# A change to a kernel

A Trainium2 kernel in raw Bass. Each change is traced through the code before it is run; then its result is given, and at the end why.

## The inputs

From the reference program:

~~~python
kernel_name = 'mk_conv_preact_d4_conv_nchw16_r4_77368a'
~~~

The reference program's inputs, by name, type and shape:

~~~text
x: float32 [8, 16, 128, 128]
L0_conv_w_experts: float32 [3, 16, 16, 3, 3]
L0_conv_bias: float32 [16]
L0_conv_fc_w: float32 [3, 16]
L0_conv_fc_b: float32 [3]
L1_conv_weight: float32 [16, 1, 3, 3]
L3_conv_w1: float32 [64, 128]
L3_conv_w2: float32 [64, 64]
L3_conv_w3: float32 [64, 64]
L3_conv_w4: float32 [64, 64]
L3_conv_w5: float32 [64, 64]
~~~

## The kernel

This version passes the check below. Parts that the changes do not touch are left out, as marked.

~~~python
from contextlib import ExitStack
import numpy as np
import concourse.bass as bass
from concourse import mybir
F32 = mybir.dt.float32
F32R = mybir.dt.float32r
ALU = mybir.AluOpType
ACT = mybir.ActivationFunctionType
AX = mybir.AxisListType
B, C, H, W = 8, 16, 128, 128
R = 8
K = H // R
P = R * C
N = K * W
Q = 4
KB = K // Q
CH = KB * W
EXPERTS = 3
HID = 64
M = P // 32
BOX = 17
RAD = BOX // 2
PITCH = W + BOX
EPS = 1e-5
WIN = 2 * R * C // 4
ORDER = (0, 2, 1, 3)
LAYERS = 4
CONSTS = {}
def _constants():
    r, c = np.divmod(np.arange(P), C)
    dr = r[None, :] - r[:, None]
    same = c[None, :] == c[:, None]
    row = np.arange(P) // C % 4
    o, oc = np.divmod(np.arange(2 * C), C)
    early = [("group", (c[None, :] // 2 == c[:, None] // 2) / (2 * R)),
             ("chan", same / R),
             ("neg_half", np.full((P, 1), -0.5)),
             ("tap_mask", np.stack([np.arange(2)[None, :] == row[:, None] - kh for kh in range(3)], 1)),
             ("ones", np.ones((P, P)))]
    channel = [("spread", np.arange(C)[:, None] == c[None, :])]
    late = [("ident", np.eye(P))]
    for kh in range(3):
        late.append((f"tap{kh}", (c[:, None] == oc[None, :]) & (row[:, None] == o[None, :] + kh)))
    late += [("box_above", same & (dr <= 0)), ("box_own", same), ("box_below", same & (dr >= 0))]
    f = np.arange(P) % HID
    late.append(("fold", (f // 32 * 8 + f % 8)[:, None] == np.arange(C)[None, :]))
    tables = []
    for n, parts in enumerate((early, channel, late)):
        at, cols = 0, []
# ... lines 50 to 57 left out
def build(nc, x, w_experts, conv_bias, fc_w, fc_b, w_depth, w1, w2, w3, w4, w5, con_early, con_channel, con_late, out):
    with ExitStack() as ctx:
        def sb(name, shape, dtype=F32):
            return ctx.enter_context(nc.sbuf_tensor(name, shape, dtype))
        def pb(name, shape):
            return ctx.enter_context(nc.psum_tensor(name, shape, F32))
        def sem(name):
            return ctx.enter_context(nc.semaphore(name))
        def const(name, rows=None):
            table, at, n = CONSTS[name]
            return tables[table][0:rows or tables[table].shape[0], at:at + n]
        xs = sb("xs", [P, B * N])
        y0 = sb("y0", [P, K, W + 2])
# ... lines 71 to 74 left out
        box_sum = sb("box_sum", [P, K + 2, PITCH])
        y3 = box_sum[:, 1:K + 1, 0:W + 2]
        near_sum = sb("near_sum", [P, K, W])
        stack = [sb(f"stack{m}", [P, K, W]) for m in range(M)]
        box_mat = sb("box_mat", [P, 3, P])
        u = sb("u", [P, M, CH])
        g = sb("g", [P, M, CH])
        g_last = sb("g_last", [P, M, CH])
        u_flat = u[:, :, :].rearrange("p m n -> p (m n)")
        g_flat = g[:, :, :].rearrange("p m n -> p (m n)")
        con0 = sb("con0", list(con_early.shape))
        NAT = 4 * P
        CHANNEL = con_channel.shape[1]
        LATE = con_late.shape[1]
        wc_in = u_flat[0:C, NAT + CHANNEL:NAT + CHANNEL + EXPERTS * C * 9].rearrange("c (n t) -> c n t", t=9)
        w1raw = g_flat[:, LATE:LATE + P]
        w5raw = g_flat[0:HID, LATE + P:LATE + 2 * P].rearrange("p (a b) -> p a b", b=HID)
        w1eff = g_flat[:, LATE + 2 * P:LATE + 2 * P + C]
        small = g_flat[:, LATE + 2 * P + C:]
        wd_in, bias_in, fcb_in = small[0:C, 0:9], small[0:C, 9:10], small[0:1, 10:10 + EXPERTS]
        tables = [con0[:, :], u_flat[0:C, NAT:NAT + CHANNEL], g_flat[:, 0:LATE]]
        wnat = u_flat[:, 0:NAT].rearrange("p (m n) -> p m n", n=P)
        wc = sb("wc", [P, EXPERTS, C, 9])
        wmix = sb("wmix", [P, 2, C * 9])
        t0 = sb("t0", [P, 3, 2 * C])
        tpart = sb("tpart", [P, 2, 3, 2 * C])
        wd = sb("wd", [P, 9])
        t1 = sb("t1", [P, 3, 2 * C])
        bias0 = sb("bias0", [P, 1])
        fcT = sb("fcT", [C, EXPERTS])
        fcb = sb("fcb", [P, EXPERTS])
        wT = sb("wT", [P, 4, P])
        w5T = sb("w5T", [P, 2, 32])
        bn = [sb(f"bn{k}", [P, Q, 6]) for k in range(4)]
        stat = sb("stat", [P, 4, 9])
        ms = [stat[:, k, 0:2] for k in range(4)]
        gs = [stat[:, k, 2:5] for k in range(4)]
        nv = [stat[:, k, 5:7] for k in range(4)]
        st = [stat[:, k, 7:9] for k in range(4)]
        pooled = sb("pooled", [C, 1])
        fcp = sb("fcp", [C, EXPERTS])
        logit = sb("logit", [P, EXPERTS])
        nmax = sb("nmax", [P, 1])
        ex = sb("ex", [P, EXPERTS + 1])
        route = sb("route", [P, EXPERTS])
        pz = pb("pz", [P, M, CH])
        pc = pb("pc", [P, 2, CH])
        po = pb("po", [P, CH])
        psm = pb("psm", [P, 512])
        s_early = sem("s_early")
        s_channel = sem("s_channel")
        s_late = sem("s_late")
        s_weights = sem("s_weights")
        x_loaded = sem("x_loaded")
        zeroed = sem("zeroed")
        setup_dve = sem("setup_dve")
        setup_pe = sem("setup_pe")
        setup_pool = sem("setup_pool")
# ... lines 133 to 147 left out
        win1_in = sem("win1_in")
        stack_in = [sem(f"stack_in{h}") for h in range(2)]
        conv_mm = [sem(f"conv_mm{k}") for k in range(3)]
        conv_evac = [sem(f"conv_evac{k}") for k in range(3)]
# ... lines 152 to 156 left out
        folded = sem("folded")
        z_mm = sem("z_mm")
        relu_done = sem("relu_done")
        clip_done = sem("clip_done")
        exp_done = sem("exp_done")
        g_written = sem("g_written")
        out_mm = sem("out_mm")
        out_evac = sem("out_evac")
        out_stored = sem("out_stored")
        xv = x.rearrange("b c (k r) w -> b r c k w", r=R)
        ov = out.rearrange("b c (k r) w -> b r c k w", r=R)
        def sample(i, j=None):
            if j is None:
                return xs[:, bass.ds(i * N, N)]
            return xs[:, bass.ds(i * N + j * CH, CH)]
        def blocks(t, j):
            return t[:, j * KB:(j + 1) * KB, :]
        def rows2(c):
            return y2[:, BOX:BOX + K * PITCH].rearrange("p (k w) -> p k w", w=PITCH)[:, c * KB:(c + 1) * KB, 0:W]
        def own_rows(t, c):
            return t[:, 1 + c * KB:1 + (c + 1) * KB, :]
        STAT = Q + 5
        NORM = 2
        ROUTE = 6
        MIX = 5
        SPREAD = 5
        WIN0 = 14 * 16
        WIN1 = 12 * 16
        LOAD = 16
        STACK = 10 * 16
        Y0 = 8
        def zn(j, q, l, m):
            return j * (Q * LAYERS * M) + (q * LAYERS + l) * M + m + 1
        def clips(j, q):
            return (1, 3) if isinstance(j, int) and (j == B - 1 or j == B - 2 and q == 0) else ()
        def carried(j, q):
            return isinstance(j, int) and j == B - 1 and q < Q - 1
        def steps(j, q, l, m, counted):
            n = sum(LAYERS * len(counted(i, p)) for i in range(j + 1) for p in range(Q) if (i, p) < (j, q))
            c = counted(j, q)
            return n + l * len(c) + c.index(m) + 1
        def clip_n(j, q, l, m):
            return steps(j, q, l, m, clips)
        def relu_n(j, q, l, m):
            if not isinstance(j, int):
                return zn(j, q, l, m)
            return steps(j, q, l, m, lambda i, p: [a for a in range(M) if a not in clips(i, p)])
        def elus(l):
            return g_last if l == LAYERS - 1 else g
        def pair_banks(i, k, n):
            return pz[:, 2:4, :] if isinstance(i, int) and (i, k, n) in ((0, 0, 1), (0, 1, 1), (1, 0, 1)) else pc
        def chunk_bank(i, c):
            if isinstance(i, int) and i == 0:
                return pz[:, c, :] if c < 2 else pc[:, c - 2, :]
            return pc[:, c % 2, :]
        def loaded(i):
            return LOAD if isinstance(i, int) and i == 0 else LOAD * (i + 2)
        def has(i):
            return not isinstance(i, int) or 0 <= i < B
        def part_before(t, p):
            if p:
                return t - 1, p - 1
            return None if isinstance(t, int) and t == 1 else (t - 2, Q - 1)
        def rounds(eng, one):
            one(1)
            with eng.Fori(2, B - 3) as t:
                one(t)
            for t in range(B - 3, B + 1):
                one(t)
        def spread(eng, i):
            eng.wait_ge(mix_step, i * MIX + MIX)
            if not (isinstance(i, int) and i == 0):
                eng.wait_ge(conv_mm[0], 2 * i)
            mixed = wmix[:, 0, :].rearrange("p (o a b) -> p a b o", a=3, b=3)
            mask = const("tap_mask").rearrange("p (a r) -> p a r", a=3)
            for kh in range(3):
                part = tpart[:, kh - 1, :, :] if kh else t0[:, :, :]
                eng.tensor_tensor(
                    part.rearrange("p b (r o) -> p b r o", o=C),
                    mixed[:, kh, :, :].unsqueeze(2).to_broadcast([P, 3, 2, C]),
                    mask[:, kh, :].unsqueeze(1).unsqueeze(3).to_broadcast([P, 3, 2, C]), ALU.mult).then_inc(spread_step, 1)
            eng.wait_ge(spread_step, i * SPREAD + 2)
            eng.tensor_tensor(t0[:, :, :], t0[:, :, :], tpart[:, 0, :, :], ALU.add).then_inc(spread_step, 1)
            eng.wait_ge(spread_step, i * SPREAD + 4)
            eng.tensor_tensor(t0[:, :, :], t0[:, :, :], tpart[:, 1, :, :], ALU.add).then_inc(spread_step, 1)
        def around(y, win, h, last):
            a, b = h * WIN, WIN - h * WIN
            lo, hi = h * K // 2, (h + 1) * K // 2
            first, end = max(lo, 1), min(hi, K - 1)
            if last:
                return [(win[1][b + 3 * C:b + 4 * C, lo:end], y[0:C, lo + 1:end + 1])]
            return [(win[0][b:b + WIN, lo:hi], y[C:5 * C, lo:hi]),
                    (win[1][a:a + WIN, lo:hi], y[3 * C:7 * C, lo:hi]),
                    (win[0][a + C:a + WIN, lo:hi], y[0:3 * C, lo:hi]),
                    (win[0][a:a + C, first:hi], y[7 * C:P, first - 1:hi - 1]),
                    (win[1][b:b + 3 * C, lo:hi], y[5 * C:P, lo:hi])]
        def windows0(eng, i, halves, last):
            for h in halves:
                eng.wait_ge(y0_written, Y0 * i + Y0 // 2 * (h + 1))
                for dst, rows in around(y0, win0, h, False):
                    eng.dma_start(dst, rows).then_inc(win0_in, 16)
                dst, rows = ((win0[1][3 * C:4 * C, K - 1:K], y0[6 * C:7 * C, K - 1:K]) if h else
                             (win0[0][0:C, 0:1], y0[C:2 * C, 0:1]))
                eng.dma_start(dst, rows).then_inc(win0_in, 16)
            if last:
                eng.wait_ge(y0_written, Y0 * i + Y0)
                for h in range(2):
                    for dst, rows in around(y0, win0, h, True):
                        eng.dma_start(dst, rows).then_inc(win0_in, 16)
        def windows1(eng, i, halves, last):
            for h in halves:
                eng.wait_ge(y1_written, 2 * i + h + 1)
                for dst, rows in around(y1, win1, h, False):
                    eng.dma_start(dst, rows).then_inc(win1_in, 16)
            if last:
                eng.wait_ge(y1_written, 2 * i + 2)
                for h in range(2):
                    for dst, rows in around(y1, win1, h, True):
                        eng.dma_start(dst, rows).then_inc(win1_in, 16)
        def stacks(eng, i, h):
            eng.wait_ge(near_rows, Q * i + 2 * h + 2)
            if not (isinstance(i, int) and i == 0):
                eng.nop(nofuse=True)
                eng.wait_ge(z_mm, zn(i - 1, 2 * h + 1, 0, M - 1))
                eng.nop(nofuse=True)
            lo, hi = h * K // 2, (h + 1) * K // 2
            up, down = max(lo, 1), max(lo - 1, 0)
            for m in range(M):
                a, b = max(2 * m - 1, 0), min(2 * m + 3, R)
                at = C * (a - 2 * m + 1)
                eng.dma_start(stack[m][at:at + C * (b - a), lo:hi], near_sum[C * a:C * b, lo:hi]).then_inc(stack_in[h], 16)
                eng.dma_start(stack[m][4 * C:6 * C, lo:hi], y3[2 * C * m:2 * C * m + 2 * C, lo:hi, 1:W + 1]).then_inc(stack_in[h], 16)
            eng.dma_start(stack[0][0:C, up:hi], near_sum[7 * C:P, up - 1:hi - 1]).then_inc(stack_in[h], 16)
            eng.dma_start(stack[3][3 * C:4 * C, down:hi - 1], near_sum[0:C, down + 1:hi]).then_inc(stack_in[h], 16)
        block = ctx.enter_context(nc.Block())
        @block.sync
        def _(sp):
            def load(i):
                sp.dma_start(xs[:, bass.ds(i * N, N)].rearrange("p (k w) -> p k w", w=W), xv[i]).then_inc(x_loaded, 16)
            def load_rows(i, first, end):
                sp.dma_start(xs[first * C:end * C, i * N:(i + 1) * N].rearrange("p (k w) -> p k w", w=W),
                             xv[i][first:end]).then_inc(x_loaded, 16)
            load(0)
            sp.dma_start(tables[0], con_early).then_inc(s_early, 16)
            def store(j):
                sp.wait_ge(out_evac, Q * j + Q)
                sp.dma_start(ov[j] if isinstance(j, int) else ov[bass.ds(j, 1)].rearrange("b r c k w -> (b r) c k w"),
                             xs[:, bass.ds(j * N, N)].rearrange("p (k w) -> p k w", w=W)).then_inc(out_stored, 16)
            def one(t):
                if has(t - 2):
                    store(t - 2)
                if has(t + 1):
                    sp.wait_ge(conv_mm[1], 2 * (t + 1))
                    sp.nop(nofuse=True)
                    windows1(sp, t + 1, range(2), True)
                first = isinstance(t, int) and t == 1
                if first:
                    sp.wait_ge(x_loaded, loaded(4))
                    load(5)
                if has(t + 2):
                    sp.wait_ge(conv_mm[0], 2 * (t + 2))
                    sp.nop(nofuse=True)
                    windows0(sp, t + 2, range(2), True)
                if has(t):
                    stacks(sp, t, 0)
                    stacks(sp, t, 1)
                if first:
                    sp.wait_ge(x_loaded, loaded(5))
                    load(6)
                    sp.wait_ge(x_loaded, loaded(6))
                    load(7)
            sp.wait_ge(x_loaded, LOAD)
            sp.dma_start(tables[2], con_late).then_inc(s_late, 16)
            load_rows(1, 0, R // 2)
            sp.wait_ge(zeroed, N_ZEROED)
            windows0(sp, 0, (0,), True)
            load_rows(1, R // 2, R)
            sp.wait_ge(x_loaded, LOAD * 3)
            load(2)
            windows1(sp, 0, (0,), True)
            sp.wait_ge(conv_mm[0], 2)
            windows0(sp, 1, (0,), True)
            sp.wait_ge(x_loaded, loaded(2))
            load(3)
            sp.wait_ge(conv_mm[0], 4)
            windows0(sp, 2, range(2), True)
            sp.wait_ge(conv_mm[1], 2)
            windows1(sp, 1, (0,), True)
            stacks(sp, 0, 0)
            sp.wait_ge(x_loaded, loaded(3))
            load(4)
            rounds(sp, one)
            store(B - 1)
            sp.wait_ge(out_stored, B * LOAD)
        @block.gpsimd
        def _(pool):
            pool.memset(wnat[:, :, :], 0.0).then_inc(zeroed, 1)
            pool.memset(w5T[:, :, :], 0.0).then_inc(zeroed, 1)
            pool.memset(win1[0][:, 0, :], 0.0).then_inc(zeroed, 1)
            pool.memset(win1[1][:, K - 1, :], 0.0).then_inc(zeroed, 1)
            for at in (0, W + 1):
                pool.memset(y1[:, :, at:at + 1], 0.0).then_inc(zeroed, 1)
            pool.memset(y2[:, :], 0.0).then_inc(zeroed, 1)
            pool.memset(box_sum[:, 0, :], 0.0).then_inc(zeroed, 1)
            pool.memset(box_sum[:, K + 1, :], 0.0).then_inc(zeroed, 1)
            pool.memset(stack[0][:, 0, :], 0.0).then_inc(zeroed, 1)
            pool.memset(stack[3][:, K - 1, :], 0.0).then_inc(zeroed, 1)
            pool.wait_ge(zeroed, N_ZEROED)
            pool.wait_ge(s_early, 16)
            def scales(i, k):
                pool.wait_ge(stat_step[k], i * STAT + STAT)
                if k < 2 and not (isinstance(i, int) and i == 0):
                    pool.wait_ge((y0_written, y1_written)[k], (Y0, 2)[k] * i)
                pool.tensor_tensor(st[k][:, 0:1], nv[k][:, 1:2], const("neg_half"), ALU.pow).then_inc(norm_step[k], 1)
                pool.wait_ge(norm_step[k], i * NORM + 1)
                pool.nop(nofuse=True)
                pool.tensor_scalar(st[k][:, 1:2], gs[k][:, 0:1], st[k][:, 0:1], -1.0, ALU.mult, ALU.mult).then_inc(norm_step[k], 1)
            def mix(i):
                n = MIX * i
                src = [wc[:, e, :, :].rearrange("p o t -> p (o t)") for e in range(EXPERTS)]
                pool.wait_ge(route_step, i * ROUTE + ROUTE)
                pool.nop(nofuse=True)
                pool.tensor_scalar(wmix[:, 0, :], src[0], route[:, 0:1], None, ALU.mult).then_inc(mix_step, 1)
                for e in range(1, EXPERTS):
                    if e > 1:
                        pool.wait_ge(mix_step, n + 2 * e - 1)
                        pool.nop(nofuse=True)
                    pool.tensor_scalar(wmix[:, 1, :], src[e], route[:, e:e + 1], None, ALU.mult).then_inc(mix_step, 1)
                    pool.wait_ge(mix_step, n + 2 * e)
                    pool.tensor_tensor(wmix[:, 0, :], wmix[:, 0, :], wmix[:, 1, :], ALU.add).then_inc(mix_step, 1)
            def normal2(i, c):
                if c == 0:
                    pool.wait_ge(norm_step[2], i * NORM + NORM)
                    pool.wait_ge(box_rows, Q * i)
                rows = rows2(c)
                one, two = (st[2][:, n:n + 1].unsqueeze(2).to_broadcast([P, KB, W]) for n in range(2))
                pool.tensor_tensor(rows, sample(i, c).rearrange("p (k w) -> p k w", w=W), one, ALU.mult).then_inc(y2_scaled, 1)
                pool.wait_ge(y2_scaled, Q * i + c + 1 - Q)
                pool.tensor_tensor(rows, rows, two, ALU.add).then_inc(y2_written, 1)
            def edges3(i):
                pool.wait_ge(conv_mm[2], Q * i + Q)
                pool.nop(nofuse=True)
                for at in (0, W + 1):
                    pool.memset(y3[:, :, at:at + 1], 0.0).then_inc(y3_edges, 1)
            def near_sums(i, c):
                if c == 0:
                    for h in range(2):
                        pool.wait_ge(stack_in[h], STACK * i)
                pool.wait_ge(y3_edges, 2 * i + 2)
                pool.wait_ge(y3_written, 2 * i + c // 2 + 1)
                y, o = blocks(y3, c), blocks(near_sum, c)
                pool.tensor_tensor(o, y[:, :, 0:W], y[:, :, 1:W + 1], ALU.add).then_inc(near_pairs_done, 1)
                pool.wait_ge(near_pairs_done, Q * i + c - 1)
                if isinstance(i, int) and i == 0 and c == 2:
                    pool.wait_ge(near_rows, 2)
                pool.tensor_tensor(o, o, y[:, :, 2:W + 2], ALU.add).then_inc(near_rows, 1)
            def one(t):
                if has(t + 1):
                    scales(t + 1, 1)
                if has(t + 2):
                    mix(t + 2)
                    spread(pool, t + 2)
                if has(t):
                    edges3(t)
                    scales(t, 3)
                    for c in range(Q):
                        near_sums(t, c)
                if has(t + 3):
                    scales(t + 3, 0)
                if has(t + 1):
                    scales(t + 1, 2)
                    for c in range(Q):
                        normal2(t + 1, c)
# ... lines 430 to 451 left out
        def _(act):
# ... lines 453 to 459 left out
            for p in range(2):
                act.dma_start(w1raw[p * HID:(p + 1) * HID, :], w1).then_inc(s_weights, 16)
                act.dma_start(w5raw[:, p, :], w5).then_inc(s_weights, 16)
            act.wait_ge(zeroed, 1)
            for p in range(2):
                for l, w in enumerate((w2, w3, w4)):
                    act.dma_start(wnat[p * HID:(p + 1) * HID, 1 + l, p * HID:(p + 1) * HID], w).then_inc(s_weights, 16)
            def normal0(i, c):
                if c == 0:
                    act.wait_ge(norm_step[0], i * NORM + NORM)
                    if not (isinstance(i, int) and i == 0):
                        act.wait_ge(win0_in, WIN0 * i)
                act.activation(blocks(y0, c)[:, :, 1:W + 1], sample(i, c).rearrange("p (k w) -> p k w", w=W), ACT.Identity,
                               bias=st[0][:, 1:2], scale=st[0][:, 0:1]).then_inc(y0_written, 1)
                if c % 2:
                    rows = slice((c - 1) * KB, (c + 1) * KB)
                    act.wait_ge(y0_written, Y0 * i + 2 * c)
                    act.copy(y0[:, rows, 0:1], y0[:, rows, 2:3]).then_inc(y0_written, 1)
                    act.copy(y0[:, rows, W + 1:W + 2], y0[:, rows, W - 1:W]).then_inc(y0_written, 1)
            def normal1(i, half):
                if half == 0:
                    act.wait_ge(norm_step[1], i * NORM + NORM)
                    if not (isinstance(i, int) and i == 0):
                        act.wait_ge(win1_in, WIN1 * i)
                rows = slice(half * K // 2, (half + 1) * K // 2)
                act.activation(y1[:, rows, 1:W + 1], sample(i).rearrange("p (k w) -> p k w", w=W)[:, rows, :], ACT.Abs,
                               bias=st[1][:, 1:2], scale=st[1][:, 0:1]).then_inc(y1_written, 1)
            def softmax_exp(i):
                act.wait_ge(route_step, i * ROUTE + 4)
                act.activation(ex[:, 0:EXPERTS], logit[:, :], ACT.Exp, bias=nmax[:, 0:1],
                               accum_out=ex[:, EXPERTS:EXPERTS + 1]).then_inc(route_exp, 1)
            def elu(j, q, l):
                def relu(m):
                    act.wait_ge(z_mm, zn(j, q, l, m))
                    act.activation(u[:, m, :], pz[:, m, :], ACT.Relu, scale=-1.0, bias=0.0).then_inc(relu_done, 1)
                def exp(m):
                    if m in clips(j, q):
                        act.wait_ge(clip_done, clip_n(j, q, l, m))
                        act.activation(u[:, m, :], u[:, m, :], ACT.Exp).then_inc(exp_done, 1)
                    else:
                        act.wait_ge(relu_done, relu_n(j, q, l, m))
                        act.activation(u[:, m, :], u[:, m, :], ACT.Exp, scale=-1.0).then_inc(exp_done, 1)
                if clips(j, q):
# ... lines 503 to 507 left out
                    exp(3)
                else:
                    relu(0)
                    for m in range(1, M):
# ... lines 512 to 514 left out
            def one(t):
                first = isinstance(t, int) and t == 1
                for p in range(4):
                    for l in range(LAYERS):
                        at = 4 * p + l
                        elu(t - 1, p, l)
                        if has(t + 1):
                            if at - first in (4, 5):
                                normal1(t + 1, at - first - 4)
                        if has(t + 2):
                            if at == 5 + first:
                                softmax_exp(t + 2)
                            if at in (6, 7, 8, 9):
                                normal0(t + 2, at - 6)
# ... lines 529 to 550 left out
        def _(pe):
            def group_sums(i, k, freed=None):
                pe.wait_ge(stat_step[k], i * STAT + Q + 2)
                if freed:
                    pe.wait_ge(stat_step[freed[1]], freed[0] * STAT + Q + 3)
                last = pe.matmul(psm[:, 16 * k:16 * k + 2], const("group"), ms[k][:, :], start=True, stop=True)
                if k == 0:
                    last = pe.matmul(psm[:, 2:3], const("chan"), ms[k][:, 0:1], start=True, stop=True)
                last.then_inc(sums_mm[k], 1)
            def logits(i):
                pe.wait_ge(route_step, i * ROUTE + 2)
                pe.matmul(psm[:, 8:8 + EXPERTS], const("ones", C), fcp[:, :], start=True, stop=True).then_inc(logits_mm, 1)
            def box_band(i, c, d):
                if d == 0:
# ... lines 565 to 568 left out
                    elif has(i + 1):
                        pe.wait_ge(conv_evac[0], Q * (i + 1) + c + 3)
                    else:
                        pe.wait_ge(conv_evac[1], Q * i + Q)
                    if isinstance(i, int) and i == 0 and c == 0:
# ... lines 574 to 581 left out
            def conv_taps(i, k, n, taps):
                if taps[0] == 0:
# ... lines 584 to 589 left out
                    elif k == 1:
                        if isinstance(i, int) and i == 0:
                            pe.wait_ge(setup_dve, SETUP_DVE)
                        else:
                            pe.wait_ge(conv_evac[2], Q * i)
                        pe.wait_ge(win1_in, WIN1 * i + WIN1)
                    else:
                        if not own:
                            pe.wait_ge(conv_evac[1], Q * i)
                        pe.wait_ge(spread_step, SPREAD * i + SPREAD)
                        pe.wait_ge(win0_in, WIN0 * i + WIN0)
                    pe.nop(nofuse=True)
                mat, win = (t1, win1) if k else (t0, win0)
                for kw in taps:
                    for m in range(4):
                        for h in range(2):
                            rows = slice((m + h) % 2 * WIN, (m + h) % 2 * WIN + WIN)
                            last = pe.matmul(pair_banks(i, k, n)[2 * C * m:2 * C * m + 2 * C, h, :], mat[rows, kw, :],
                                             blocks(win[m // 2], n + 2 * h)[rows, :, kw:kw + W], start=kw == 0, stop=kw == 2)
                if taps[-1] == 2:
                    last.then_inc(conv_mm[k], 1)
            def layer(j, q, l):
                top, bottom = slice(0, HID), slice(HID, P)
                for m in range(M):
                    if l == 0:
                        if q > 0:
                            pe.wait_ge(g_written, zn(j, q - 1, LAYERS - 1, m))
                        elif not (isinstance(j, int) and j == 0):
                            pe.wait_ge(g_written, zn(j - 1, Q - 1, LAYERS - 1, m))
                        if isinstance(j, int) and j == 0 and q == 0 and m % 2 == 0:
                            pe.wait_ge(conv_evac[2 - m], (2, 2 * Q)[m // 2])
                        if m == 0 and q < 2:
                            pe.wait_ge(stack_in[q], STACK * j + STACK)
                        pe.nop(nofuse=True)
                        pe.matmul(pz[:, m, :], wT[0:6 * C, 0, :], blocks(stack[m], q)[0:6 * C],
                                  start=True, stop=True).then_inc(z_mm, 1)
                    else:
                        pe.wait_ge(g_written, zn(j, q, l - 1, m))
                        pe.nop(nofuse=True)
                        for rows, to in ((top, bottom), (bottom, top)) if m % 2 else ((top, top), (bottom, bottom)):
                            last = pe.matmul(pz[to, m, :], wT[rows, l, rows], g[rows, m, :], start=True, stop=True)
                        last.then_inc(z_mm, 1)
            def last_layer(j, q):
                pe.wait_ge(g_written, zn(j, q, LAYERS - 1, M - 1))
                for m in range(M):
                    last = pe.matmul(po[32 * m:32 * m + 32, :], w5T[:, m % 2, :], elus(LAYERS - 1)[:, m, :],
                                     start=True, stop=True)
                last.then_inc(out_mm, 1)
            def one(t):
                first = isinstance(t, int) and t == 1
                for p in range(4):
                    for l in range(LAYERS):
                        at = 4 * p + l
                        layer(t - 1, p, l)
                        if l == 0 and part_before(t, p):
                            last_layer(*part_before(t, p))
                        if has(t):
                            if at == 2:
                                box_band(t, 0, 0)
                                box_band(t, 0, 1)
                            if at == 3:
                                box_band(t, 0, 2)
                                box_band(t, 1, 0)
                            if at == 4:
                                box_band(t, 1, 1)
                            if at == 5:
                                box_band(t, 1, 2)
                                box_band(t, 2, 0)
                            if at == 6:
                                box_band(t, 2, 1)
                                box_band(t, 2, 2)
                            if at == 7:
                                box_band(t, 3, 0)
                                box_band(t, 3, 1)
                            if at == 8:
                                box_band(t, 3, 2)
                        if has(t + 1):
                            if first and at < 2:
                                conv_taps(t + 1, 0, at, range(3))
                            elif at == 0:
                                conv_taps(t + 1, 0, 1, (2,))
                            if at == 9:
                                conv_taps(t + 1, 1, 0, (0, 1))
                            if at == 10:
                                conv_taps(t + 1, 1, 0, (2,))
                            if at == 11:
                                conv_taps(t + 1, 1, 1, (0, 1))
                            if at == 12:
                                conv_taps(t + 1, 1, 1, (2,))
                        if has(t + 2):
                            if at == 13:
                                conv_taps(t + 2, 0, 0, (0, 1))
                            if at == 14:
                                conv_taps(t + 2, 0, 0, (2,))
                            if at == 15:
                                conv_taps(t + 2, 0, 1, (0, 1))
                        if at == 3 + first and has(t + 1):
                            group_sums(t + 1, 1)
                        if at == 4 + first and has(t + 2):
                            logits(t + 2)
                        if at == 9 and has(t):
                            group_sums(t, 3)
                        if at == 10 and has(t + 3):
                            group_sums(t + 3, 0)
                        if at == 14 and has(t + 1):
                            group_sums(t + 1, 2)
            def spread_channels():
                pe.wait_ge(s_channel, 16 * N_CHANNEL_DMA)
                pe.matmul(pc[:, 0, 0:EXPERTS * C * 9], const("spread", C), wc_in[:, :, :].rearrange("c n t -> c (n t)"),
                          start=True, stop=True)
                pe.matmul(pc[:, 0, 500:509], const("spread", C), wd_in[:, :], start=True, stop=True)
                pe.matmul(pc[:, 0, 510:511], const("spread", C), bias_in[:, :], start=True, stop=True)
                pe.matmul(pc[:, 0, 440:440 + EXPERTS], const("ones", 1), fcb_in[:, :], start=True, stop=True).then_inc(setup_pe, 1)
# ... lines 703 to 706 left out
            pe.wait_ge(s_late, 16)
            pe.wait_ge(setup_dve, 3)
            for n in range(4):
                last = pe.transpose(pz[:, :, :].rearrange("p a n -> p (a n)")[:, n * P:(n + 1) * P], wnat[:, n, :], const("ident"))
            last.then_inc(setup_pe, 1)
            pe.matmul(po[:, 16:16 + C], w5raw[:, :, :].rearrange("k p c -> k (p c)"), const("fold", HID),
                      start=True, stop=True).then_inc(setup_pe, 1)
            conv_taps(0, 0, 0, range(3))
# ... lines 715 to 722 left out
            group_sums(0, 2)
            conv_taps(1, 0, 0, range(3))
            conv_taps(1, 0, 1, range(3))
            for c in range(Q):
                for d in range(3):
                    box_band(0, c, d)
                if c == 1:
                    group_sums(1, 1)
            group_sums(0, 3)
            group_sums(3, 0)
            conv_taps(1, 1, 0, range(3))
            conv_taps(1, 1, 1, range(3))
            group_sums(1, 2)
            rounds(pe, one)
            last_layer(B - 1, Q - 1)
        @block.vector
        def _(dve):
            def setup_natural():
                dve.wait_ge(s_weights, 16 * N_WEIGHT_DMA)
                dve.wait_ge(zeroed, 2)
                dve.tensor_reduce(w1eff[:, :], w1raw[:, :].rearrange("p (c e) -> p c e", e=8), AX.X, ALU.add).then_inc(setup_dve, 1)
                dve.wait_ge(setup_dve, 2)
                for p in range(2):
                    half = slice(p * HID, (p + 1) * HID)
                    for at in range(p * C, p * C + 3 * C, C):
                        dve.tensor_copy(wnat[half, 0, at:at + C], w1eff[half, :])
                    last = dve.tensor_scalar(wnat[half, 0, (4 + p) * C:(5 + p) * C], w1eff[half, :], -1.0, None, ALU.mult)
                last.then_inc(setup_dve, 1)
            def setup_channels():
                dve.wait_ge(setup_pe, 1)
                dve.tensor_copy(wc[:, :, :, :].rearrange("p n o t -> p (n o t)"), pc[:, 0, 0:EXPERTS * C * 9])
                dve.tensor_copy(wd[:, :], pc[:, 0, 500:509])
                dve.tensor_copy(bias0[:, :], pc[:, 0, 510:511])
                dve.tensor_copy(fcb[:, :], pc[:, 0, 440:440 + EXPERTS]).then_inc(setup_dve, 1)
            def setup_transposed():
                dve.wait_ge(setup_pe, 2)
                dve.tensor_copy(wT[:, :, :].rearrange("p m n -> p (m n)"), pz[:, 0, :]).then_inc(setup_dve, 1)
                dve.wait_ge(setup_pe, 3)
                for p in range(2):
                    for odd in range(2):
                        at = C * (p ^ odd)
                        last = dve.tensor_scalar(w5T[p * HID:(p + 1) * HID, odd, at:at + C], po[p * HID:(p + 1) * HID, 16:16 + C],
                                                 0.025, None, ALU.mult)
                    last.then_inc(setup_dve, 1)
            def setup_depthwise():
                dve.wait_ge(s_late, 16)
                for kh in range(3):
                    for kw in range(3):
                        if kh:
                            dve.wait_ge(setup_dve, 4 + 3 * kh + kw)
                            dve.scalar_tensor_tensor(out=t1[:, kw, :], in0=const(f"tap{kh}"), scalar=wd[:, 3 * kh + kw:3 * kh + kw + 1],
                                                     in1=t1[:, kw, :], op0=ALU.mult, op1=ALU.add).then_inc(setup_dve, 1)
                        else:
                            dve.tensor_scalar(t1[:, kw, :], const("tap0"), wd[:, kw:kw + 1], None, ALU.mult).then_inc(setup_dve, 1)
            def chunk_stats(i, k, c):
                if k == 0:
                    if c == 0:
                        dve.wait_ge(x_loaded, loaded(i))
                else:
                    dve.wait_ge(conv_evac[k - 1], Q * i + (ORDER.index(c) if k < 3 else c) + 1)
                dve.nop(nofuse=True)
                dve.bn_stats(bn[k][:, c, :], sample(i, c)).then_inc(stat_step[k], 1)
            def merge_stats(i, k):
                dve.wait_ge(stat_step[k], i * STAT + Q)
                dve.nop(nofuse=True)
                dve.bn_aggr(ms[k][:, :], bn[k][:, :, :].rearrange("p q s -> p (q s)")).then_inc(stat_step[k], 1)
                dve.wait_ge(stat_step[k], i * STAT + Q + 1)
                dve.scalar_tensor_tensor(out=ms[k][:, 1:2], in0=ms[k][:, 0:1], scalar=ms[k][:, 0:1], in1=ms[k][:, 1:2],
                                         op0=ALU.mult, op1=ALU.add).then_inc(stat_step[k], 1)
            def group_var(i, k):
                n = 3 if k == 0 else 2
                dve.wait_ge(sums_mm[k], i + 1)
                dve.tensor_copy(gs[k][:, 0:n], psm[:, 16 * k:16 * k + n]).then_inc(stat_step[k], 1)
                dve.wait_ge(stat_step[k], i * STAT + Q + 3)
                dve.scalar_tensor_tensor(out=nv[k][:, 0:1], in0=gs[k][:, 0:1], scalar=gs[k][:, 0:1], in1=gs[k][:, 1:2],
                                         op0=ALU.mult, op1=ALU.subtract).then_inc(stat_step[k], 1)
                dve.wait_ge(stat_step[k], i * STAT + Q + 4)
                dve.tensor_scalar(nv[k][:, 1:2], nv[k][:, 0:1], -1.0, EPS, ALU.mult, ALU.add).then_inc(stat_step[k], 1)
            def pool_features(i):
                dve.wait_ge(norm_step[0], i * NORM + NORM)
                dve.tensor_scalar(pooled[:, :], gs[0][0:C, 2:3], st[0][0:C, 0:1], st[0][0:C, 1:2], ALU.mult, ALU.add).then_inc(route_step, 1)
                dve.wait_ge(route_step, i * ROUTE + 1)
                dve.tensor_scalar(fcp[:, :], fcT[:, :], pooled[:, 0:1], None, ALU.mult).then_inc(route_step, 1)
            def softmax_in(i):
                dve.wait_ge(logits_mm, i + 1)
                dve.tensor_tensor(logit[:, :], psm[:, 8:8 + EXPERTS], fcb[:, :], ALU.add).then_inc(route_step, 1)
                dve.wait_ge(route_step, i * ROUTE + 3)
                dve.tensor_reduce(nmax[:, :], logit[:, :], AX.X, ALU.max, negate=True).then_inc(route_step, 1)
            def route_out(i):
                dve.wait_ge(route_exp, i + 1)
                dve.reciprocal(nmax[:, :], ex[:, EXPERTS:EXPERTS + 1]).then_inc(route_step, 1)
                dve.wait_ge(route_step, i * ROUTE + 5)
                dve.tensor_scalar(route[:, :], ex[:, 0:EXPERTS], nmax[:, 0:1], None, ALU.mult).then_inc(route_step, 1)
            def evacuate(i, k, c):
                if k < 2:
                    dve.wait_ge(conv_mm[k], 2 * i + c % 2 + 1)
                    o = pair_banks(i, k, c % 2)[:, c // 2, :]
                else:
                    dve.wait_ge(conv_mm[k], Q * i + c + 1)
                    o = chunk_bank(i, c)
# ... lines 823 to 825 left out
                elif k == 1:
                    ins = dve.tensor_tensor(sample(i, c), o, sample(i, c), ALU.add)
                else:
                    ins = dve.scalar_tensor_tensor(out=sample(i, c), in0=o, scalar=1.0 / (BOX * BOX), in1=sample(i, c),
                                                   op0=ALU.mult, op1=ALU.add)
                ins.then_inc(conv_evac[k], 1)
            def elu(j, q, l):
                def clip(m):
                    dve.wait_ge(z_mm, zn(j, q, l, m))
                    dve.tensor_scalar(u[:, m, :], pz[:, m, :], 0.0, None, ALU.min).then_inc(clip_done, 1)
                def join(l, m, q=q):
                    dve.wait_ge(exp_done, zn(j, q, l, m))
                    dve.scalar_tensor_tensor(out=elus(l)[:, m, :], in0=u[:, m, :], scalar=-1.0, in1=pz[:, m, :],
                                             op0=ALU.add, op1=ALU.max).then_inc(g_written, 1)
                if not clips(j, q):
# ... lines 841 to 845 left out
                elif q > 0 and carried(j, q - 1):
                    join(LAYERS - 1, 3, q - 1)
                clip(1)
                join(l, 0)
                join(l, 1)
                clip(3)
                join(l, 2)
                if l == LAYERS - 1 and not carried(j, q):
                    join(l, 3)
            def output(j, q):
                dve.wait_ge(out_mm, Q * j + q + 1)
                dve.tensor_tensor(sample(j, q), po[:, :], sample(j, q), ALU.add).then_inc(out_evac, 1)
            def box_scan(i, c):
                if c == 0:
                    if not (isinstance(i, int) and i == 0):
                        dve.wait_ge(conv_mm[2], Q * i)
                        for h in range(2):
                            dve.wait_ge(stack_in[h], STACK * i)
                dve.wait_ge(y2_written, Q * i + c + 1)
                n = KB * PITCH
                dve.tensor_tensor_scan(own_rows(box_sum, c).rearrange("p k w -> p (k w)"), y2[:, c * n + BOX:(c + 1) * n + BOX],
                                       y2[:, c * n:(c + 1) * n], 0.0, ALU.add, ALU.subtract).then_inc(box_rows, 1)
            def normal3(i, h):
                if h == 0:
                    dve.wait_ge(norm_step[3], i * NORM + NORM)
                rows = slice(h * K // 2, (h + 1) * K // 2)
                dve.tensor_scalar(y3[:, rows, 1:W + 1], sample(i).rearrange("p (k w) -> p k w", w=W)[:, rows, :], st[3][:, 0:1],
                                  st[3][:, 1:2], ALU.mult, ALU.add).then_inc(y3_written, 1)
            def normal2_first():
                dve.wait_ge(norm_step[2], NORM)
                dve.wait_ge(zeroed, N_ZEROED)
                for c in range(Q):
                    dve.tensor_scalar(rows2(c), sample(0, c).rearrange("p (k w) -> p k w", w=W), st[2][:, 0:1], st[2][:, 1:2],
                                      ALU.mult, ALU.add).then_inc(y2_written, 1)
            def near_first():
                normal3(0, 0)
                normal3(0, 1)
                dve.wait_ge(y3_edges, 2)
                dve.wait_ge(y3_written, 2)
                for c in range(2):
                    y, o = blocks(y3, c), blocks(near_sum, c)
                    dve.tensor_tensor(o, y[:, :, 0:W], y[:, :, 1:W + 1], ALU.add).then_inc(near_pairs_first, 1)
                    dve.wait_ge(near_pairs_first, c + 1)
                    dve.tensor_tensor(o, o, y[:, :, 2:W + 2], ALU.add).then_inc(near_rows, 1)
# ... lines 890 to 977 left out
            def evacuate_pair(i, k, n):
                for c in (n, n + 2):
                    evacuate(i, k, c)
            def stats_of(i, k, chunks):
                for c in chunks:
                    chunk_stats(i, k, c)
# ... lines 984 to 994 left out
            for d, side in enumerate(("above", "own", "below")):
                last = dve.tensor_copy(box_mat[:, d, :], const(f"box_{side}"))
            last.then_inc(matrices, 1)
            evacuate_pair(0, 0, 0)
            stats_of(0, 1, (0, 2))
# ... lines 1000 to 1051 left out
SETUP_DVE = 6 + 9
N_ZEROED = 11
N_CHANNEL_DMA = 6
N_WEIGHT_DMA = 4 + 6
_INS = ["x", "L0_conv_w_experts", "L0_conv_bias", "L0_conv_fc_w", "L0_conv_fc_b", "L1_conv_weight",
        "L3_conv_w1", "L3_conv_w2", "L3_conv_w3", "L3_conv_w4", "L3_conv_w5"]
def kernel(**inputs):
# ... lines 1059 to 1064 left out
    for name, a in given.items():
        arrays[f"in_{name}_dram"] = a
        args.append(nc.dram_tensor(f"in_{name}_dram", a.shape, mybir.dt.from_np(a.dtype), kind="ExternalInput").ap())
    args.append(nc.dram_tensor("out_0_dram", (B, C, H, W), F32, kind="ExternalOutput").ap())
# ... lines 1069 to 1072 left out
~~~

## The check

Each version is built for the chip and then run in the instruction-level simulator with its race detector on. The run must end, and the outputs must be finite and agree with the reference within bounds. A version can fail by a data race, a semaphore race, a deadlock, NaN or inf, wrong values, a read of memory that it has not written, or a refusal by the build. The simulator fills memory that was never written with NaN and refuses most reads of bytes that still belong to an earlier tile.

## Change 1, to the kernel above

~~~diff
--- before.py
+++ after.py
@@ -104,7 +104,7 @@
         fcT = sb("fcT", [C, EXPERTS])
         fcb = sb("fcb", [P, EXPERTS])
         wT = sb("wT", [P, 4, P])
-        w5T = sb("w5T", [P, 2, 32])
+        w5T = sb("w5T", [P, 32])
         bn = [sb(f"bn{k}", [P, Q, 6]) for k in range(4)]
         stat = sb("stat", [P, 4, 9])
         ms = [stat[:, k, 0:2] for k in range(4)]
@@ -183,7 +183,7 @@
         WIN0 = 14 * 16
         WIN1 = 12 * 16
         LOAD = 16
-        STACK = 10 * 16
+        STACK = 14 * 16
         Y0 = 8
         def zn(j, q, l, m):
             return j * (Q * LAYERS * M) + (q * LAYERS + l) * M + m + 1
@@ -283,11 +283,12 @@
             up, down = max(lo, 1), max(lo - 1, 0)
             for m in range(M):
                 a, b = max(2 * m - 1, 0), min(2 * m + 3, R)
-                at = C * (a - 2 * m + 1)
-                eng.dma_start(stack[m][at:at + C * (b - a), lo:hi], near_sum[C * a:C * b, lo:hi]).then_inc(stack_in[h], 16)
-                eng.dma_start(stack[m][4 * C:6 * C, lo:hi], y3[2 * C * m:2 * C * m + 2 * C, lo:hi, 1:W + 1]).then_inc(stack_in[h], 16)
+                top, bottom = C * (a - 2 * m + 1), C * (b - 2 * m)
+                eng.dma_start(stack[m][top:3 * C, lo:hi], near_sum[C * a:C * (2 * m + 2), lo:hi]).then_inc(stack_in[h], 16)
+                eng.dma_start(stack[m][3 * C:5 * C, lo:hi], y3[2 * C * m:2 * C * m + 2 * C, lo:hi, 1:W + 1]).then_inc(stack_in[h], 16)
+                eng.dma_start(stack[m][5 * C:5 * C + bottom, lo:hi], near_sum[2 * C * m:C * b, lo:hi]).then_inc(stack_in[h], 16)
             eng.dma_start(stack[0][0:C, up:hi], near_sum[7 * C:P, up - 1:hi - 1]).then_inc(stack_in[h], 16)
-            eng.dma_start(stack[3][3 * C:4 * C, down:hi - 1], near_sum[0:C, down + 1:hi]).then_inc(stack_in[h], 16)
+            eng.dma_start(stack[3][7 * C:P, down:hi - 1], near_sum[0:C, down + 1:hi]).then_inc(stack_in[h], 16)
         block = ctx.enter_context(nc.Block())
         @block.sync
         def _(sp):
@@ -351,7 +352,7 @@
         @block.gpsimd
         def _(pool):
             pool.memset(wnat[:, :, :], 0.0).then_inc(zeroed, 1)
-            pool.memset(w5T[:, :, :], 0.0).then_inc(zeroed, 1)
+            pool.memset(w5T[:, :], 0.0).then_inc(zeroed, 1)
             pool.memset(win1[0][:, 0, :], 0.0).then_inc(zeroed, 1)
             pool.memset(win1[1][:, K - 1, :], 0.0).then_inc(zeroed, 1)
             for at in (0, W + 1):
@@ -618,21 +619,19 @@
                             pe.wait_ge(g_written, zn(j - 1, Q - 1, LAYERS - 1, m))
                         if isinstance(j, int) and j == 0 and q == 0 and m % 2 == 0:
                             pe.wait_ge(conv_evac[2 - m], (2, 2 * Q)[m // 2])
-                        if m == 0 and q < 2:
-                            pe.wait_ge(stack_in[q], STACK * j + STACK)
-                        pe.nop(nofuse=True)
-                        pe.matmul(pz[:, m, :], wT[0:6 * C, 0, :], blocks(stack[m], q)[0:6 * C],
-                                  start=True, stop=True).then_inc(z_mm, 1)
+                        if m == 0 and q % 2 == 0:
+                            pe.wait_ge(stack_in[q // 2], STACK * j + STACK)
                     else:
                         pe.wait_ge(g_written, zn(j, q, l - 1, m))
-                        pe.nop(nofuse=True)
-                        for rows, to in ((top, bottom), (bottom, top)) if m % 2 else ((top, top), (bottom, bottom)):
-                            last = pe.matmul(pz[to, m, :], wT[rows, l, rows], g[rows, m, :], start=True, stop=True)
-                        last.then_inc(z_mm, 1)
+                    pe.nop(nofuse=True)
+                    for rows, to in ((top, bottom), (bottom, top)) if m % 2 else ((top, top), (bottom, bottom)):
+                        src = g[rows, m, :] if l else blocks(stack[m], q)[rows]
+                        last = pe.matmul(pz[to, m, :], wT[rows, l, rows], src, start=True, stop=True)
+                    last.then_inc(z_mm, 1)
             def last_layer(j, q):
                 pe.wait_ge(g_written, zn(j, q, LAYERS - 1, M - 1))
                 for m in range(M):
-                    last = pe.matmul(po[32 * m:32 * m + 32, :], w5T[:, m % 2, :], elus(LAYERS - 1)[:, m, :],
+                    last = pe.matmul(po[32 * m:32 * m + 32, :], w5T[:, :], elus(LAYERS - 1)[:, m, :],
                                      start=True, stop=True)
                 last.then_inc(out_mm, 1)
             def one(t):
@@ -744,9 +743,9 @@
                 dve.wait_ge(setup_dve, 2)
                 for p in range(2):
                     half = slice(p * HID, (p + 1) * HID)
-                    for at in range(p * C, p * C + 3 * C, C):
+                    for at in range(5 * C * p, 5 * C * p + 3 * C, C):
                         dve.tensor_copy(wnat[half, 0, at:at + C], w1eff[half, :])
-                    last = dve.tensor_scalar(wnat[half, 0, (4 + p) * C:(5 + p) * C], w1eff[half, :], -1.0, None, ALU.mult)
+                    last = dve.tensor_scalar(wnat[half, 0, (3 + p) * C:(4 + p) * C], w1eff[half, :], -1.0, None, ALU.mult)
                 last.then_inc(setup_dve, 1)
             def setup_channels():
                 dve.wait_ge(setup_pe, 1)
@@ -759,11 +758,8 @@
                 dve.tensor_copy(wT[:, :, :].rearrange("p m n -> p (m n)"), pz[:, 0, :]).then_inc(setup_dve, 1)
                 dve.wait_ge(setup_pe, 3)
                 for p in range(2):
-                    for odd in range(2):
-                        at = C * (p ^ odd)
-                        last = dve.tensor_scalar(w5T[p * HID:(p + 1) * HID, odd, at:at + C], po[p * HID:(p + 1) * HID, 16:16 + C],
-                                                 0.025, None, ALU.mult)
-                    last.then_inc(setup_dve, 1)
+                    dve.tensor_scalar(w5T[p * HID:(p + 1) * HID, C * p:C * p + C], po[p * HID:(p + 1) * HID, 16:16 + C],
+                                      0.025, None, ALU.mult).then_inc(setup_dve, 1)
             def setup_depthwise():
                 dve.wait_ge(s_late, 16)
                 for kh in range(3):
~~~

### Trace

1. The diff, hunk by hunk.
 - `w5T` shrinks from `[P, 2, 32]` to `[P, 32]` in SBUF.
 - `STACK` goes from `10 * 16` to `14 * 16`, for semaphores `stack_in[0]` and `stack_in[1]`.
 - `stacks` sends three DMAs per `m` instead of two, into all eight 16-partition blocks of `stack[m]`. The edge DMA of `stack[3]` moves from `3 * C:4 * C` to `7 * C:P`.
 - The `w5T` memset gets a 2-D index.
 - `layer` computes l = 0 as two 64-row matmuls into `pz[to, m, :]`. The `stack_in` wait moves from `q < 2` with `stack_in[q]` to `q % 2 == 0` with `stack_in[q // 2]`.
 - `last_layer` uses one `w5T` for every m.
 - `setup_natural` writes other columns of `wnat[:, 0, :]`.
 - `setup_transposed` writes one `w5T` column block per half.

2. `w5T`: 256 bytes per partition become 128, so space falls. Its memset is still the second `zeroed` increment, and `setup_natural` has `dve.wait_ge(zeroed, 2)` ahead of the DVE writes. p=0 writes `[0:64, 0:16]` and p=1 writes `[64:128, 16:32]`; the other columns are zero. Each p increments `setup_dve` once, two in all, as before, so `SETUP_DVE = 6 + 9` still holds.

3. Does dropping the odd variant of `w5T` exchange the two output rows for odd m? Formerly l = 0 did not swap and l = 1, 2, 3 swapped, three swaps in all, which `C * (p ^ odd)` undid. Now l = 0 swaps too, making four, so row p ends in half p for every m. The single table is correct.

4. DMA shapes in `stacks`.
 - m=0: a=0, b=3, top=16, bottom=48. `stack[0][16:48]` takes `near_sum[0:32]`, `[48:80]` takes `y3[0:32]`, `[80:128]` takes `near_sum[0:48]`. All sizes match.
 - m=1: a=1, b=5, top=0, bottom=48. `[0:48]` takes `near_sum[16:64]`, `[80:128]` takes `near_sum[32:80]`.
 - m=3: a=5, b=8, top=0, bottom=32. `[0:48]` takes `near_sum[80:128]`, `[80:112]` takes `near_sum[96:128]`.
 - The edges fill `stack[0][0:16]` and `stack[3][112:128]`.
 The count is 4*3 + 2 = 14 DMAs per half, which is `STACK`. Users of `STACK` in `near_sums`, `box_scan` and `layer` all read the constant.

5. Weights against this layout. The top half holds near 2m-1, 2m, 2m+1 and y3 2m. p=0 fills columns 0, 16, 32 with `w1eff` and 48 with its negative. The bottom half holds y3 2m+1, then near 2m, 2m+1, 2m+2. p=1 fills 80, 96, 112 and puts the negative at 64. After the transpose, `wT[rows, 0, rows]` contains exactly these blocks. Values agree with the old sum of nine minus the centre.

6. Are partitions 96:128 of the stacks, now read, written everywhere? For m=0..2, `[80:128]` is filled for every k in the half. For m=3, `[112:128]` is filled at k 0..6 by h=0 and at k 7..14 by h=1: `down = max(lo - 1, 0)` is 7 for h=1. k=15 comes from the memset `stack[3][:, K - 1, :]`, which covers all partitions. `stack[0][0:16]` at k=0 likewise comes from its memset. Coverage is complete.

7. Are the paired matmuls legal together? They use different row tiles. For odd m, top goes to partitions 64:128 and bottom to 0:64; for even m they stay put. The Trainium skill (PSUM page) places a collision per bank and 32-partition quadrant, and these quadrants are disjoint. Both carry `start=True, stop=True`, so no cleared bits are needed later. The increment is on the later matmul, and MATMULs complete in program order according to the TensorE page. The `z_mm` count stays one per m.

8. The moved wait. Step 6 shows `stack[3][112:128, 7]` is written by the h=1 batch, counted on `stack_in[1]`. KB=4, so q=1 reads `blocks(stack[3], 1)`, k 4..7, with the bottom rows included. Formerly q=1 waited for `stack_in[1] >= STACK * j + STACK`. Now q=0 waits for `stack_in[0]`, q=1 waits for neither, and `stack_in[1]` is waited for only at q=2. Does another chain bring h=1's completion to PE before q=1?

9. Middle trip, t=4: `layer(3, 1, 0)` is at=4. At at=2 and 3, PE issued `box_band(4, 0, ...)`. Its waits are partly left out, but it consumes box sums, and `box_scan(4, 0)` first waits for `stack_in[h] >= STACK * 4` for both h, hence for `stacks(3, 1)`. If `box_band` waits for `box_rows`, as its input requires, the read is ordered through DVE. The same chain serves j=0 through `box_scan(1, 0)`, up to j=6 through `box_scan(7, 0)`.

10. Last trip, t=8: `has(8)` is false, so there is no `box_band(8)`, no `box_scan(8)` and no `near_sums(8)`. The samples end at 7. The completion of `stacks(7, 1)` takes `stack_in[1]` to STACK * 8. Printed waits for that value: only `layer(7, 2, 0)`, after q=1. `layer(7, 1, 0)` waits for `g_written` of (7, 0, 3, m), which comes from the ELU of q=0, which depends on `stack_in[0]`. `store(6)` and `store(7)` on SP are later than the stacks, but they wait on `out_evac`, and PE waits on nothing that follows the h=1 DMAs.

11. Could queue order close it? `stacks(sp, 7, 0)` precedes `stacks(sp, 7, 1)` on SP, and PE waits only for the first batch. The Trainium skill (DMA page) states that completion is not FIFO per issuing engine, and here the needed batch is the later one, so even FIFO would not help. In the other direction `stacks(7, 1)` waits only for `z_mm` of (6, 3, 0, 3), well before (7, 1, 0). The write and the read of `stack[3][112:128, 7, :]` are therefore unordered for j=7, m=3, q=1.

12. Effect in time: h=1 is issued in round 7, and PE reaches the read after three more layers of (6, 3) and four of (7, 0), so the bytes may well have landed and values may be right. The race detector looks for ordering, and none is found. Late data would be sample 6's row, which is finite, so NaN is not expected.

13. Ranking: the unordered read of row 7 of `stack[3]` in the last sample is the one fault found. Layout, weights, counts and banks all close. The remaining doubt is a left-out DVE or ACT line waiting for `stack_in[1]` at STACK * 8, or a detector that reports only accesses overlapping in time. The forecast is a data race.

Verdict before the run: it fails with a data race (chance of passing: 17 in 100).

### Result

The version failed with a data race.

~~~text
RaceCondition: Single-core race (core 0)
READ(stack3) without proper synchronization with prior op WRITE(stack3) that updates stack_in1 to 1792, but this READ only waited on stack_in1 >= 1568. The prior op is SDMA packets on HWDGE queue of SP (qSPDynamicHW) engines 0,1,2,3,4,5,6,7,8,9,10,11,12,13,14,15 (#412 on engine 0).
Prior Instruction I-511 :  SP DMACopy out=[dt.float32@stack3_set+230272:[[2048, 16], [1, 1024]]] in=[dt.float32@near_sum_set+1024:[[2048, 16], [1, 1024]]] queue=qSPDynamicHW mode=Copy oob_is_err=True cce_op=AluOpType.bypass single_packet=False ant_dge_precooked=False  update:S[stack_in1]+=16
Current Instruction I-5457 :  PE Matmult out=[dt.float32@pz_set+1536:[[2048, 64], [1, 512]]] in=[dt.float32@stack3_set+131584:[[2048, 64], [1, 512]], dt.float32@wT_set+32832:[[512, 64], [1, 64]]] start_tensor_calc=True stop_tensor_calc=True tile_size=(64, 64) tile_position=(64, 0)  update:S[z_mm]++1
~~~

## Trying a fix

Steps 8 to 11 found it: the `stack3` write at 230272 starts at partition 112, row 7; the read at 131584 covers `q=1`, `m=3`. The write reaches 1792 = 8*224; PE had waited only for 1568. PE needs `stack_in[1]` before `q=1`.

~~~diff
--- before.py
+++ after.py
@@ -620,6 +620,6 @@
                         if isinstance(j, int) and j == 0 and q == 0 and m % 2 == 0:
                             pe.wait_ge(conv_evac[2 - m], (2, 2 * Q)[m // 2])
-                        if m == 0 and q % 2 == 0:
-                            pe.wait_ge(stack_in[q // 2], STACK * j + STACK)
+                        if m == 0 and q < 2:
+                            pe.wait_ge(stack_in[q], STACK * j + STACK)
                     else:
                         pe.wait_ge(g_written, zn(j, q, l - 1, m))
~~~

Each sample now waits for all 14 DMAs of both halves before `q=1`; `q=2` and `q=3` follow in PE order. `stacks` for the next sample still waits on `z_mm` of `q=1` or `q=3`, so the counts stay ordered. The second batch needs `near_rows` and an earlier `z_mm`, not this sample's `q=1`, so no printed cycle arises. A fault hidden by the race, in values or left-out lines, remains possible but unlikely. Chance of passing: 92 in 100.

The patched version passed the check.

The run confirms that PE's wait for `stack_in[1]` at `q=1` closes the reported race and that no second fault that this check can see stood behind it; the patched version was not run on a chip. The count in the try is 14 DMAs for each half, so 28 for each sample. The patch cures the fault. It gives up only the change's move of that wait to `q=2`, and with it any start of `q=1` before the whole h=1 batch has landed. By the printed lines a narrower wait would also do: of the `q=1` matmuls only the bottom one of `m=3` reads bytes that the h=1 batch writes, so the wait could stand before `m=3` alone. That form was not run.

## Why change 1 failed

The rule comes from the code and the message: a read must be ordered after the write of the bytes it reads, for example by a wait for the write's full count or by a chain of waits through other engines that contains one. The original kernel had the same row-7 spill, in `stack[3][3 * C:4 * C]`, and `if m == 0 and q < 2:` with `stack_in[q]` protected it. The Trainium skill (DMA page) adds that only the full count shows landed data, so a chip could read sample 6's row there.

The trace in hindsight. The forecast of the trace was right. Steps 8 and 10 decided it: row 7 belongs to the h=1 batch, and the last sample has no later `box_scan` to order the read. The reported pair is the one that step 11 names.

Step 11 is false where it says "`stacks(7, 1)` waits only for `z_mm` of (6, 3, 0, 3)": `stacks` first waits for `near_rows` at `Q * i + 2 * h + 2`, which is 32. That does not order the read.

Step 9 rested on the left-out waits of `box_band`. The failing run settles the doubts of step 13: no unseen line gave PE the missing wait, and the detector reported the pair. The patched version passed, so the trace missed no second fault that this check can see.

To carry over. When a semaphore wait is moved later, check each read that now comes before it: see whether a write counted on that semaphore touches its bytes, as an edge DMA with a shifted row range does (`down = max(lo - 1, 0)`). If one does, see that something else orders the read in every iteration, also in the last, where waits from the next sample are missing.
